# A change to a kernel

A Trainium2 kernel in raw Bass. Each change is traced through the code before it is run; then its result is given, and at the end why.

## The inputs

From the reference program:

~~~python
kernel_name = 'mk_gps_d1_gnn_r8_0d0820'
~~~

The reference program's inputs, by name, type and shape:

~~~text
x: float32 [1250, 512]
src: int32 [40000]
dst: int32 [40000]
L0_gnn_W1: float32 [512, 1024]
L0_gnn_b1: float32 [1024]
L0_gnn_W2: float32 [1024, 512]
L0_gnn_b2: float32 [512]
L0_gnn_eps: float32 [1]
L0_mix_W_qkv: float32 [1536, 512]
L0_mix_W_out: float32 [512, 512]
L0_mix_b_out: float32 [512]
L0_ffn_router_w: float32 [16, 512]
L0_ffn_router_b: float32 [16]
L0_ffn_w1: float32 [16, 256, 512]
L0_ffn_b1: float32 [16, 256]
L0_ffn_w2: float32 [16, 512, 256]
L0_ffn_b2: float32 [16, 512]
~~~

## The kernel

This version passes the check below. Parts that the changes do not touch are left out, as marked.

~~~python
from contextlib import ExitStack
import concourse.bass as bass
from concourse import mybir
P = 128
N = 1250
D = 512
NT = 10
LAST = N - (NT - 1) * P
KD = D // P
HEADS, DH = 8, 64
PAIRS = HEADS // 2
BLOCKS = [(0, 418), (418, 416), (834, 416)]
BW = 418
FC_TILES = [range(0, 3), range(3, 6), range(6, 8), range(8, 10)]
LN_GROUPS = NT // 2
NEEDS = [-(-(o + n) // P) for o, n in BLOCKS]
HID = 1024
KH = HID // P
EDGES = 40000
CE = 125
CP = 80
CJ = 4
NC = CP * CJ
WD = 16
NW = NT * P // WD
WPG = P // WD
WCOL = NT * WD
RING = 2
WBUF = 8
OHW = P + WCOL
RW = max(-(-EDGES * WD // (N * CE)) + 1, 1) * OHW
USUAL = [-(-EDGES * max(0, min(WD, N - w * WD)) // (N * CE)) + 1 for w in range(NW)]
FIRST = [sum(USUAL[:w]) for w in range(NW + 1)]
HALVES = [sorted({0, n // 2}) for n in USUAL]
BEFORE = [sum(len(h) for h in HALVES[:w]) for w in range(NW + 1)]
EXP = 16
DFF = 256
KF = DFF // P
EW = KD * DFF + KF * D
MAXT = 2 * N // P + EXP + 5
EPS = 1e-5
SCALE = DH ** -0.5
CAP = NT * P
XS_ROWS = EXP * CAP + 6 * P
DW = D + 2
YS = N + XS_ROWS
FILLS = [range(i * (XS_ROWS // P) // HEADS * P, (i + 1) * (XS_ROWS // P) // HEADS * P) for i in range(HEADS)]
FAR_DOWN = -3.0e38
WHOLE = 12582912.0
FAR = 1000.0
def layer(nc, x, src, dst, wqkv, wo, bo, gw1, gb1, gw2, gb2, geps, rw, rb, ew, eb1, eb2, out):
    f32r = mybir.dt.float32r
    f32, f16, bf16, i32 = mybir.dt.float32, mybir.dt.float16, mybir.dt.bfloat16, mybir.dt.int32
    ALU = mybir.AluOpType
    ACT = mybir.ActivationFunctionType
    X = mybir.AxisListType.X
    xn_rows = nc.dram_tensor("xn_rows", [NT * P, D], f32, kind="Internal").ap()
    xs = nc.dram_tensor("slots", [XS_ROWS, DW], f32, kind="Internal").ap()
    ys = nc.dram_tensor("expert_rows", [YS + 2 * N, D], f32, kind="Internal").ap()
    with ExitStack() as ctx:
        def sb(name, shape, dt=f32):
            return ctx.enter_context(nc.sbuf_tensor(name, shape, dt))
        def sem(name):
            return ctx.enter_context(nc.semaphore(name))
        SLAB = 198848
        SLAB_AT = -(-nc.sbuf_base // 32) * 32
        arena = sb("arena", [P, SLAB // 4])
        def at(a, shape, parts=P):
            n = 1
            for s in shape:
                n *= s
            v = arena[0:parts, a // 4:a // 4 + n]
            if len(shape) == 2:
                v = v.rearrange("p (a b) -> p a b", b=shape[1])
            if len(shape) == 3:
                v = v.rearrange("p (a b c) -> p a b c", b=shape[1], c=shape[2])
            return v
        def split_tensor(name, a, shape):
            return nc.alloc_sbuf_tensor_at(name, [P] + shape, f32r, offset=SLAB_AT + a, align_bytes=8)
        A_T, RINGB, VALB = 0, 10240, 24576
        XN, RSTT, SET0 = 27216, 47696, 68176
        SETB = 3 * 4 * N + 120
        TMPK = SET0 + SETB
        SET1 = 88416
        NPB = 2
        RSTB = RINGB + 7648
        SPAREB = RSTB + 4 * D
        QT, KT, VT = 117408, 137408, 157888
        XR = VT + 4 * NT * D
        K32, Q32, VAT = SET0, VT, SET1 + 8192
        PROBS = SET0 + 4 * PAIRS * N
# ... lines 92 to 103 left out
        NCP = NC + max(USUAL)
# ... lines 105 to 132 left out
        HB = 3 * P
        h_hi = split_tensor("h_hi", HHI, [KH, HB])
        h_lo = split_tensor("h_lo", HHI + 4 * KH * HB, [KH, HB])
        h_32 = at(HHI + 4 * KH * HB, [KH, HB])
        xr = at(VT + NT * D * 4, [NT, D])
        x2n_t = at(VT + NT * D * 4 - 4096, [2, KD, P])
        x2n = at(XN - 160, [NT, DW])
        E_BASE = 16384 // 4
        def expert_at(e):
            return E_BASE + (EXP - 1 - e) * EW
        S = 4 * (E_BASE + EXP * EW)
        xg = at(S, [2, DW])
        xg_t = at(S + 4128, [2, KD, P])
        hg_t = at(S + 8224, [2, KF, P])
        y_sb = at(S + 10272, [2, D])
        yg = at(4 * E_BASE, [2, NT, D])
        def small(k, *shape):
            return at(640 * k, list(shape))
        logits, prob, tmp, oh1, oh2, rank, gates = (small(k, NT, EXP) for k in range(7))
        red, red2, red3, top_e, sums_red, sums_red2 = (at(4480 + 40 * k, [NT]) for k in range(6))
# ... lines 153 to 157 left out
        tskip = at(9664, [MAXT, EXP])
        gates_t = at(S + 14368, [NT * P], parts=EXP)
        gate_diag = at(5120, [NT, P])
        tile_facts = at(13312, [MAXT, 2])
        facts, row_facts, next_facts = (at(13824 + 64 * k, [2, 2]) for k in range(3))
        dest = at(14080, [2]).bitcast(i32)
        w1_now = at(S + 19488, [2, KD * DFF])
        ident = sb("ident", [P, P])
        spare_col = sb("spare_col", [CE, 2, 1])
        spare_f = sb("spare_f", [CE, 4])
        spare_i = sb("spare_i", [CE, 1], i32)
        bias_b2, bias_bo = sb("bias_b2", [P, D]), sb("bias_bo", [P, D])
        iota16 = sb("iota16", [P, WCOL], f16)
        tri = sb("tri", [P, P], bf16)
        ones = sb("ones", [P, P], bf16)
        mask16 = sb("mask16", [P, NT * EXP], bf16)
        win_idx = sb("win_idx", [CP, NW])
        chunk_idx = sb("chunk_idx", [CP, CJ])
        chunk_neg = sb("chunk_neg", [CP, CJ])
        first5 = sb("first5", [CP, CJ])
        last5 = sb("last5", [CP, CJ])
        mincol = sb("mincol", [NW, 2])
        minrow = sb("minrow", [1, 2 * NW])
        bounds = sb("bounds", [1, NW, 2], i32)
        extras = sb("extras", [1, NW // 2], i32)
        valid = sb("valid", [P, NT])
        einv = sb("einv", [P, EXP])
        thr = sb("thr", [P, NT])
        tidx = sb("tidx", [P, MAXT])
        below = sb("below", [P, EXP, EXP])
        eps_c = sb("eps_c", [P, 1])
        eps1 = sb("eps1", [P, 1])
        b1 = sb("b1", [P, KH])
        rw_sb = sb("rw_sb", [P, KD, EXP])
        rb_sb = sb("rb_sb", [P, EXP])
        b2_sb = sb("b2_sb", [EXP, D])
        eb1_sb = sb("eb1_sb", [P, EXP * KF])
        ebase = sb("ebase", [P, EXP])
        seen = sb("seen", [P, EXP], bf16)
        seen_f = sb("seen_f", [P, EXP])
        tbase = sb("tbase", [P, MAXT], i32)
        stats = sb("stats", [P, NT, 6])
        mv = sb("mv", [P, NT, 2])
        std = sb("std", [P, NT])
        rstd = sb("rstd", [P, NT])
        gate = sb("gate", [P, 2, NT])
        row_ids = sb("row_ids", [P, NT])
        spill = sb("spill", [P, 1])
        slot = sb("slot", [P, 2, NT], i32)
        te = sb("te", [P, MAXT], i32)
        lies_at = sb("lies_at", [P, MAXT], i32)
        npair = sb("npair", [P, 1], i32)
        bank = [ctx.enter_context(nc.psum_tensor(f"bank{i}", [P, 512], f32)) for i in range(8)]
        AV, AW, NB = 4, (5, 7), 6
        def window_at(w):
            return bank[AW[w // 2 % 2]][:, w % 2 * WCOL:w % 2 * WCOL + WCOL]
        x_in = [sem(f"x_in{i}") for i in range(LN_GROUPS)]
        edges_in, bias_in, b1_in, rw_in, rb_in, b2_in, eps_in = (
            sem(s) for s in ("edges_in", "bias_in", "b1_in", "rw_in", "rb_in", "b2_in", "eps_in"))
        wk_in, wq_in, wv_in, w1_in, w2_in, wo_in, eb1_in = (sem(s) for s in ("wk_in", "wq_in", "wv_in", "w1_in", "w2_in", "wo_in", "eb1_in"))
        ew_in = [sem(f"ew_in{e}") for e in range(EXP)]
        zero_filled = sem("zero_filled")
        xpad_ready, zeros_ready, pool_chain, consts_ready = (
            sem(s) for s in ("xpad_ready", "zeros_ready", "pool_chain", "consts_ready"))
        base_ready, bias_ready = sem("base_ready"), sem("bias_ready")
        dve_chain, var_ready, std_ready, xn_ready = (sem(s) for s in ("dve_chain", "var_ready", "std_ready", "xn_ready"))
        xnt_ps, xnt_saved = sem("xnt_ps"), sem("xnt_saved")
        proj_ps, proj_saved = sem("proj_ps"), sem("proj_saved")
        edge_ready, edge_ps, edge_saved, min_ps = (sem(s) for s in ("edge_ready", "edge_ps", "edge_saved", "min_ps"))
        marks_ready, mins_ps, mincol_ready, bounds_ready = (
            sem(s) for s in ("marks_ready", "mins_ps", "mincol_ready", "bounds_ready"))
        onehots_ready, onehots_used = sem("onehots_ready"), sem("onehots_used")
        spare_ready, spare_used, spare_in = sem("spare_ready"), sem("spare_used"), sem("spare_in")
        xn_stored, xn_hi_ready, xn_lo_ready = (sem(n) for n in ("xn_stored", "xn_hi_ready", "xn_lo_ready"))
        base_in = [sem(f"base_in{i}") for i in range(LN_GROUPS)]
        spare_chain, spare_waited = sem("spare_chain"), sem("spare_waited")
        chunks_ready, cols_ready = sem("chunks_ready"), sem("cols_ready")
        window_saved = sem("window_saved")
        neigh_ps, rst_ready, rstt_ps, rstt_saved = (sem(s) for s in ("neigh_ps", "rst_ready", "rstt_ps", "rstt_saved"))
        qk_ps, p0_ready, p1_ready, av_step, av_saved = (
            sem(s) for s in ("qk_ps", "p0_ready", "p1_ready", "av_step", "av_saved"))
        v_saved = sem("v_saved")
        q_split, k_split, proj_rest = sem("q_split"), sem("k_split"), sem("proj_rest")
        out_ps, out_added = sem("out_ps"), sem("out_added")
        w2_hi_ready, w2_lo_ready = sem("w2_hi_ready"), sem("w2_lo_ready")
        wo_hi_ready, wo_lo_ready, o_hi_ready = (sem(n) for n in ("wo_hi_ready", "wo_lo_ready", "o_hi_ready"))
        w1_hi_ready, w1_lo_ready, rst_hi_ready, rst_lo_ready = (
            sem(n) for n in ("w1_hi_ready", "w1_lo_ready", "rst_hi_ready", "rst_lo_ready"))
        hid_ps, hid_hi, hid_lo = sem("hid_ps"), sem("hid_hi"), sem("hid_lo")
        mix_ps, x2_ready = sem("mix_ps"), sem("x2_ready")
        var2_ready, std2_ready, x2n_ready, x2nt_ps, x2nt_saved, logit_ps = (
            sem(s) for s in ("var2_ready", "std2_ready", "x2n_ready", "x2nt_ps", "x2nt_saved", "logit_ps"))
        shifted_ready, exp_ready, mask_ready, rank_ps, slots_ready, route_ready = (
            sem(s) for s in ("shifted_ready", "exp_ready", "mask_ready", "rank_ps", "slots_ready", "route_ready"))
        gates_ready, gt_ps, gt_saved, gb_ps, gb_added = (
            sem(s) for s in ("gates_ready", "gt_ps", "gt_saved", "gb_ps", "gb_added"))
        scattered, w_ready = sem("scattered"), sem("w_ready")
        xg_in = [sem(f"xg_in{i}") for i in range(2)]
        xgt_ps = [sem(f"xgt_ps{i}") for i in range(2)]
        xgt_saved = [sem(f"xgt_saved{i}") for i in range(2)]
        w1_ready = [sem(f"w1_ready{i}") for i in range(2)]
        h_ps = [sem(f"h_ps{i}") for i in range(2)]
        hg_ready = [sem(f"hg_ready{i}") for i in range(2)]
        y_ps = [sem(f"y_ps{i}") for i in range(2)]
        y_saved = [sem(f"y_saved{i}") for i in range(2)]
        y_stored = [sem(f"y_stored{i}") for i in range(2)]
        yg_in = [sem(f"yg_in{i}") for i in range(LN_GROUPS)]
        y_free = [sem(f"y_free{i}") for i in range(2)]
        diag_ready, dest_steps, facts_read, ys_done, res_ready, stored, rows_landed = (
            sem(n) for n in ("diag_ready", "dest_steps", "facts_read", "ys_done", "res_ready", "stored", "rows_landed"))
        def rows(t):
            return LAST if t == NT - 1 else P
        projections = ([(which, 0, b) for b in range(len(BLOCKS)) for which in ("k", "q")]
                       + [(which, p, b) for p in range(1, PAIRS) for which in ("k", "q") for b in range(len(BLOCKS))])
        turned_before = [[t for t in range(NEEDS[b - 1] if b else 0, NEEDS[b])] if (which, p) == ("k", 0) else []
                         for which, p, b in projections]
        NPROJ = len(projections)
        steps = [(p, b, t) for p in range(PAIRS) for b in range(len(BLOCKS)) for t in range(NT)]
        NS = len(steps)
        NM = PAIRS * len(BLOCKS)
        NPRE = NPROJ + NT
        HIGH_FROM = 8
        RAW = 9
        PREP, FROM, EARLY = 4, 8, 16
        EVERY = 1.675
        pe_after, act_after, dve_after = ([[] for _ in range(NPRE + NS)] for _ in range(3))
        def start(w):
            return FROM + w * (NPRE - FROM) / EARLY if w < EARLY else NPRE + (w - EARLY) * EVERY
        summed = []
        def used(made):
            return made + (2 if made >= NPRE - 1 else 1)
        for w in range(NW):
            for k in range(USUAL[w]):
# ... lines 291 to 308 left out
        def load_ys(engine, k):
            engine.wait_ge(ys_done, 1)
            of = ys[YS + k * N:YS + k * N + N, :]
            of_v = of[0:(NT - 1) * P, :].rearrange("(t p) d -> p t d", p=P)
            for i in range(LN_GROUPS):
                last = min(2 * i + 2, NT - 1)
                engine.dma_start(yg[:, k, 2 * i:last, :], of_v[:, 2 * i:last, :]).then_inc(yg_in[i], 16)
            engine.dma_start(yg[0:LAST, k, NT - 1, :], of[(NT - 1) * P:N, :]).then_inc(yg_in[LN_GROUPS - 1], 16)
        @block.sync
        def _(sp):
            xv = x[0:(NT - 1) * P, :].rearrange("(t p) d -> p t d", p=P)
            def tiles_of_x(i, landed):
                sp.dma_start(xr[:, 2 * i:min(2 * i + 2, NT - 1), :],
                             xv[:, 2 * i:min(2 * i + 2, NT - 1), :]).then_inc(landed, 16)
            def columns_of_w(i, landed):
                sp.dma_start(w_qkv[:, (i + 1) % 3, :, :], wqkv[:, :, i * D:(i + 1) * D]).then_inc(landed, 16)
# ... lines 325 to 331 left out
            sp.wait_ge(xpad_ready, 1)
            sp.dma_start(xr[0:LAST, NT - 1, :], x[(NT - 1) * P:N, :]).then_inc(x_in[LN_GROUPS - 1], 16)
            columns_of_w(2, wv_in)
            sp.dma_start(eb1_sb[:, :], eb1.rearrange("(c p) -> p c", p=P),
                         allow_slow_non_contiguous=True).then_inc(eb1_in, 16)
            sp.wait_ge(xn_ready, NT)
            sp.dma_start(xn_rows.rearrange("(t p) d -> p t d", p=P), xn[:, :, :]).then_inc(xn_stored, 16)
# ... lines 339 to 345 left out
            def expert(e):
                sp.dma_start(arena[:, expert_at(e):expert_at(e) + EW], ew[e]).then_inc(ew_in[e], 16)
            def rows_of(i):
                return xs[bass.ds(sp.value_load(tbase[0:1, bass.ds(i, 1)], min_val=0, max_val=XS_ROWS - P), P), :]
            xn_v = xn_rows.rearrange("(t p) d -> p t d", p=P)
            for i in [LN_GROUPS - 1] + list(range(LN_GROUPS - 1)):
                if i == LN_GROUPS - 1:
                    sp.wait_ge(xpad_ready, 2)
                    sp.dma_start(xr[0:LAST, NT - 1, :], x[(NT - 1) * P:N, :]).then_inc(base_in[i], 16)
                tiles_of_x(i, base_in[i])
                sp.dma_start(xn[:, 2 * i:2 * i + 2, :], xn_v[:, 2 * i:2 * i + 2, :]).then_inc(base_in[i], 16)
# ... lines 357 to 365 left out
            def count_expert(e):
                sp.wait_ge(ew_in[e], 16)
                sp.sem_inc(w_ready, 1)
# ... lines 369 to 384 left out
            for t in range(NT):
                sp.wait_ge(res_ready, t + 1)
                sp.dma_start(out[t * P:t * P + rows(t), :], xr[0:rows(t), t, :]).then_inc(stored, 16)
            sp.wait_ge(stored, 16 * NT)
        @block.gpsimd
        def _(pool):
            count = [0]
            def link(ins):
                count[0] += 1
                ins.then_inc(pool_chain, 1)
                pool.wait_ge(pool_chain, count[0])
            link(pool.memset(xr[96:P, NT - 1, :], 0.0))
            pool.sem_inc(xpad_ready, 1)
            link(pool.memset(ident[:, :], 0.0))
# ... lines 399 to 408 left out
            pool.dma_start(eps_c[:, :], geps.partition_broadcast(P)).then_inc(eps_in, 16)
            pool.dma_start(b2_sb[:, :], eb2).then_inc(b2_in, 16)
            link(pool.memset(seen[:, :], 0.0))
            link(pool.memset(seen_f[:, :], 0.0))
# ... lines 413 to 422 left out
            def ramp(t, pattern, base=0, per_partition=0):
                link(pool.iota(t, pattern=pattern, base=base, channel_multiplier=per_partition,
                               allow_small_or_imprecise_dtypes=True))
            ramp(iota16[:, :], [[1, WCOL]])
            ramp(win_idx[:, :], [[1, NW]])
# ... lines 428 to 442 left out
            def split_pair(p):
                pool.wait_ge(proj_saved, min(6 * (p + 1), RAW))
                for hi, lo, of, ready in ((k_hi, k_lo, k_t, k_split), (q_hi, q_lo, q_t, q_split))[:2 - p]:
                    link(pool.tensor_copy(hi[p][:, :], of[:, p, :]))
                    link(pool.tensor_tensor(lo[p][:, :], of[:, p, :], hi[p][:, :].bitcast(f32), ALU.subtract))
                    pool.sem_inc(ready, 1)
            def window_columns(w):
                if w == 0:
                    pool.wait_ge(chunks_ready, 1)
                if w >= WBUF:
                    pool.wait_ge(onehots_ready, BEFORE[w - WBUF + 1])
                n = USUAL[w]
                lo = pool.value_load(bounds[0:1, w, 0:1], min_val=0, max_val=NC - 1)
                to = window_cols[:, w % WBUF, :, 0:n]
                link(pool.tensor_copy(to, edge_cols[:, :, bass.ds(lo, n)]))
                link(pool.tensor_scalar(to[:, 0, :], to[:, 0, :], float(-WCOL * w), None, ALU.add))
                pool.sem_inc(cols_ready, 1)
            pairs, links, chunk = (pool.alloc_register(f"pool_{s}") for s in ("pairs", "links", "chunk"))
            pool.reg_mov(pairs, 0)
            pool.reg_mov(links, 0)
            def link_spare(ins):
                ins.then_inc(spare_chain, 1)
                pool.reg_add(links, links, 1)
                pool.wait_ge(spare_chain, pool.snap(links, min_val=1, max_val=16 * NW * NC))
                pool.sem_inc(spare_waited, 1)
            def spare_chunks(w):
                both = pool.value_load(extras[0:1, w // 2:w // 2 + 1], min_val=0, max_val=2 * NC)
                with pool.If(both > 0):
                    pool.wait_ge(xn_stored, 16)
                    for v in (w, w + 1):
                        spare_window(v)
            def spare_window(w):
                extra = pool.value_load(bounds[0:1, w, 1:2], min_val=0, max_val=NC)
                with pool.If(extra > 0):
                    lo = pool.value_load(bounds[0:1, w, 0:1], min_val=0, max_val=NC - 1)
                    pool.reg_mov(chunk, lo + USUAL[w])
                    code, inside, to, block = (spare_f[:, i:i + 1] for i in range(4))
                    with pool.Fori(0, extra):
                        pool.wait_ge(spare_used, pool.snap(pairs, min_val=0, max_val=NW * NC) + 1)
# ... lines 482 to 490 left out
                        link_spare(pool.tensor_scalar(block, block, -WHOLE, None, ALU.add))
                        link_spare(pool.tensor_scalar(to, block, float(-WD), code, ALU.mult, ALU.add))
                        link_spare(pool.tensor_scalar(code, block, float(P), spare_col[:, 1, :], ALU.mult, ALU.add))
                        link_spare(pool.tensor_copy(spare_i[:, :], code))
                        link_spare(pool.tensor_scalar(to, to, float(1 + w % WPG * WD), inside, ALU.add, ALU.mult))
                        link_spare(pool.tensor_scalar(to, to, -1.0, None, ALU.add))
                        pool.indirect_dma_start(
                            out=spare_rows, out_offset=None, in_=xn_rows,
                            in_offset=bass.IndirectOffsetOnAxis(ap=spare_i[:, :], axis=0)).then_inc(spare_in, 16)
                        pool.tensor_scalar(spare_to, iota16[0:CE, 0:P], to, None, ALU.is_equal).then_inc(spare_ready, 1)
                        pool.reg_add(pairs, pairs, 1)
                        pool.reg_add(chunk, chunk, 1)
# ... lines 503 to 508 left out
            pool.wait_ge(rst_ready, NT)
            link(pool.memset(xr[96:P, NT - 1, :], 0.0))
            pool.sem_inc(xpad_ready, 1)
            for t in (8, 9) + tuple(range(8)):
                r = rows(t)
                pool.wait_ge(base_in[t // 2], 48 if t // 2 == LN_GROUPS - 1 else 32)
                pool.tensor_tensor(xr[0:r, t, :], xr[0:r, t, :], xn[0:r, t, :], ALU.add).then_inc(base_ready, 1)
            pool.wait_ge(zero_filled, 16 * HEADS)
            for t in range(NT):
                pool.wait_ge(slots_ready, 1 + sum(1 for tiles in FC_TILES if tiles[-1] < t))
                for k in range(2):
                    pool.indirect_dma_start(
                        out=xs, out_offset=bass.IndirectOffsetOnAxis(ap=slot[0:rows(t), k, t:t + 1], axis=0),
                        in_=x2n[0:rows(t), t, :], in_offset=None).then_inc(scattered, 16)
            pool.wait_ge(route_ready, 1)
            n = pool.value_load(npair[0:1, 0:1], min_val=1, max_val=(MAXT - 3) // 2)
# ... lines 525 to 536 left out
        def _(act):
            copy = ACT.Copy
            def deviation(i):
                act.wait_ge(var_ready, i + 1)
                act.activation(std[:, 2 * i:2 * i + 2], std[:, 2 * i:2 * i + 2], ACT.Sqrt).then_inc(std_ready, 1)
            def save_turned(t):
                act.wait_ge(xnt_ps, t + 1)
                act.activation(xn_t[:, :, t * P:(t + 1) * P],
                               bank[6 + t % 2][:, :].rearrange("p (k n) -> p k n", k=KD),
                               copy).then_inc(xnt_saved, 1)
# ... lines 547 to 587 left out
            def save_attention(m):
                p, b = m // len(BLOCKS), m % len(BLOCKS)
                o, n = BLOCKS[b]
                act.wait_ge(av_step, NT * (m + 1))
                act.activation(o_hi[p][:, o:o + n], bank[AV][:, 0:n], copy).then_inc(o_hi_ready, 1)
            for s, (p, b, t) in enumerate(steps):
                n = BLOCKS[b][1]
                kt = rows(t)
                if s >= NT and t == 0:
                    save_attention(s // NT - 1)
# ... lines 598 to 621 left out
            def exponents(f):
                tt = slice(FC_TILES[f][0], FC_TILES[f][-1] + 1)
                act.wait_ge(shifted_ready, f + 1)
                act.activation(prob[:, tt, :], logits[:, tt, :], ACT.Exp).then_inc(exp_ready, 1)
# ... lines 626 to 629 left out
            for f, tiles in enumerate(FC_TILES):
# ... lines 631 to 633 left out
                for m in range(KH):
                    if tiles[0] == 0:
                        act.activation(w2_hi[:, m, :], w2[:, m, :], copy).then_inc(w2_hi_ready, 1)
                    act.wait_ge(hid_ps, g + 1)
                    act.activation(h_32[:, m, 0:n], bank[g % 4][:, 0:n], ACT.Relu, bias=b1[:, m:m + 1])
                    act.activation(h_hi[:, m, 0:n], bank[g % 4][:, 0:n], ACT.Relu,
                                   bias=b1[:, m:m + 1]).then_inc(hid_hi, 1)
                    g += 1
                    if tiles[0] and m == 5:
# ... lines 643 to 652 left out
            for tiles in FC_TILES[:-1]:
                for t in tiles:
                    act.wait_ge(gt_ps, t + 1)
                    act.activation(gates_t[:, t * P:(t + 1) * P], bank[t % 2][0:EXP, 0:P], copy).then_inc(gt_saved, 1)
            for a in range(2):
                act.wait_ge(xgt_ps[a], 1)
# ... lines 659 to 663 left out
            with act.Fori(0, n) as j:
                for a in range(2):
                    e = act.value_load(te[0:1, bass.ds(2 * j + a, 1)], min_val=0, max_val=EXP - 1)
                    act.wait_ge(h_ps[a], j + 1)
                    for m in range(KF):
                        ins = act.activation(hg_t[:, a, m, :], bank[a][:, m * P:(m + 1) * P], ACT.Gelu,
                                             bias=eb1_sb[:, bass.ds(e * KF + m, 1)])
                    ins.then_inc(hg_ready[a], 1)
                for a in range(2):
# ... lines 673 to 681 left out
            for t in FC_TILES[-1]:
                act.wait_ge(gt_ps, t + 1)
                act.activation(gates_t[:, t * P:(t + 1) * P], bank[t % 2][0:EXP, 0:P], copy).then_inc(gt_saved, 1)
            load_ys(act, 1)
        @block.vector
        def _(dve):
            count = [0]
            def link(ins):
                count[0] += 1
                ins.then_inc(dve_chain, 1)
                dve.wait_ge(dve_chain, count[0])
            def spread(i):
                dve.wait_ge(x_in[i], 32 if i == LN_GROUPS - 1 else 16)
                if i == LN_GROUPS - 1:
                    dve.wait_ge(xpad_ready, 1)
                for t in (2 * i, 2 * i + 1):
                    ins = dve.bn_stats(stats[:, t, :], xr[:, t, :])
                link(ins)
                for t in (2 * i, 2 * i + 1):
                    ins = dve.bn_aggr(mv[:, t, :], stats[:, t, :])
                link(ins)
                dve.tensor_scalar_add(std[:, 2 * i:2 * i + 2], mv[:, 2 * i:2 * i + 2, 1], EPS).then_inc(var_ready, 1)
            spread(0)
            for i in range(LN_GROUPS):
# ... lines 706 to 709 left out
                for t in (2 * i, 2 * i + 1):
                    dve.tensor_scalar(xn[:, t, :], xr[:, t, :], mv[:, t, 0:1], rstd[:, t:t + 1],
                                      ALU.subtract, ALU.mult).then_inc(xn_ready, 1)
            dve.wait_ge(edges_in, 32)
# ... lines 714 to 793 left out
            def keep_projection_rest(g):
                which, p, b = projections[g]
                o, n = BLOCKS[b]
                hi, lo, scale = (k_hi, k_lo, 1.0) if which == "k" else (q_hi, q_lo, SCALE)
                dve.wait_ge(proj_saved, g + 1)
                dve.scalar_tensor_tensor(out=lo[p][:, o:o + n], in0=bank[g % 5][:, 0:n], scalar=scale,
                                         in1=hi[p][:, o:o + n].bitcast(f32), op0=ALU.mult,
                                         op1=ALU.subtract).then_inc(proj_rest, 1)
# ... lines 802 to 813 left out
            def keep_rest(m):
                p, (o, n) = m // len(BLOCKS), BLOCKS[m % len(BLOCKS)]
                dve.wait_ge(o_hi_ready, m + 1)
                dve.tensor_tensor(o_lo[p][:, o:o + n], bank[AV][:, 0:n], o_hi[p][:, o:o + n].bitcast(f32),
                                  ALU.subtract).then_inc(av_saved, 1)
            for s, (p, b, t) in enumerate(steps):
                n = BLOCKS[b][1]
                kt = rows(t)
                if s >= NT and t == 0:
                    keep_rest(s // NT - 1)
# ... lines 824 to 840 left out
            def add_out(t):
                r = rows(t)
                dve.wait_ge(base_ready, min(t + 3, NT))
                dve.wait_ge(bias_ready, 1)
                link(dve.tensor_tensor(xr[0:r, t, :], xr[0:r, t, :], bias_b2[0:r, :], ALU.add))
                dve.wait_ge(out_ps, t + 1)
                dve.tensor_tensor(xr[0:r, t, :], xr[0:r, t, :], bank[(5 + t) % 8][0:r, :], ALU.add).then_inc(out_added, 1)
            for half, tiles in enumerate((range(0, 4), range(4, 6))):
                for t in tiles:
# ... lines 850 to 857 left out
            def over_e(a, n):
                return a.unsqueeze(2).to_broadcast([P, n, EXP])
            def over_t(a, n):
                return a.unsqueeze(1).to_broadcast([P, n, EXP])
            def pick(f):
                tiles = FC_TILES[f]
# ... lines 864 to 904 left out
            def tally(f):
                tiles = FC_TILES[f]
                mask_v = mask16[:, tiles[0] * EXP:(tiles[-1] + 1) * EXP].rearrange("p (t e) -> p e t", e=EXP)
                link(dve.tensor_reduce(total, mask_v, X, ALU.add))
                link(dve.tensor_tensor(seen_f[:, :], seen_f[:, :], total, ALU.add))
                link(dve.tensor_copy(seen[:, :], seen_f[:, :]))
# ... lines 911 to 926 left out
            for f, tiles in enumerate(FC_TILES):
# ... lines 928 to 943 left out
                for t in tiles:
                    r = rows(t)
                    dve.wait_ge(mix_ps, t + 1)
                    link(dve.tensor_tensor(xr[0:r, t, :], xr[0:r, t, :], bank[4 + t % 2][0:r, :], ALU.add))
                    dve.sem_inc(x2_ready, 1)
                    link(dve.bn_stats(stats[:, t, :], xr[:, t, :]))
                    link(dve.bn_aggr(mv[:, t, :], stats[:, t, :]))
                    dve.tensor_scalar_add(std[:, t:t + 1], mv[:, t, 1:2], EPS).then_inc(var2_ready, 1)
                    dve.wait_ge(std2_ready, t + 1)
                    link(dve.reciprocal(rstd[:, t:t + 1], std[:, t:t + 1]))
                    dve.tensor_scalar(x2n[:, t, 0:D], xr[:, t, :], mv[:, t, 0:1], rstd[:, t:t + 1],
                                      ALU.subtract, ALU.mult).then_inc(x2n_ready, 1)
            pick(len(FC_TILES) - 1)
# ... lines 957 to 972 left out
            dve.tensor_single_scalar(npair[:, :], npair[:, :], 1, op=ALU.arith_shift_right)
            link(dve.tensor_reduce(tsum, tskip, X, ALU.add))
            dve.tensor_scalar(lies_at[:, :], te[:, :], float(-EW), float(expert_at(0)), ALU.mult, ALU.add)
            link(dve.scalar_tensor_tensor(out=tbase[:, :], in0=tidx[:, :], scalar=float(P), in1=tsum,
                                          op0=ALU.mult, op1=ALU.add))
            dve.sem_inc(route_ready, 1)
            dve.tensor_scalar(tile_facts[:, :, 0], te[:, :], -1.0, float(EXP), ALU.mult, ALU.add)
            dve.tensor_scalar(tile_facts[:, :, 1], tbase[:, :], spill[:, 0:1], None, ALU.add)
            weigh(len(FC_TILES) - 1)
            for a in range(2):
                dve.sem_inc(y_saved[a], 1)
                dve.sem_inc(y_free[a], 1)
            def take_w1(a, i):
                e = dve.value_load(te[0:1, bass.ds(i, 1)], min_val=0, max_val=EXP - 1)
                lies = dve.value_load(lies_at[0:1, bass.ds(i, 1)], min_val=expert_at(EXP - 1), max_val=expert_at(0))
                dve.wait_ge(w_ready, e + 1)
                dve.tensor_copy(w1_now[:, a, :], arena[:, bass.ds(lies, KD * DFF)]).then_inc(w1_ready[a], 1)
            for a in range(2):
                take_w1(a, a)
            for t in range(NT):
                ins = dve.tensor_scalar(gate_diag[:, t, :], ident[:, :], gate[:, 1, t:t + 1], None, ALU.mult)
            ins.then_inc(diag_ready, 1)
            n = dve.value_load(npair[0:1, 0:1], min_val=1, max_val=(MAXT - 3) // 2)
            for a in range(2):
                dve.wait_ge(xg_in[a], 16)
            dve.tensor_copy(row_facts, xg[:, :, D:DW]).then_inc(facts_read, 1)
            dve.wait_ge(facts_read, 1)
            with dve.Fori(0, n) as j:
                for a in range(2):
                    dve.wait_ge(xg_in[a], 16 * (j + 2))
                dve.tensor_copy(next_facts, xg[:, :, D:DW]).then_inc(facts_read, 1)
                for a in range(2):
                    dve.wait_ge(h_ps[a], j + 1)
                    take_w1(a, 2 * j + 2 + a)
                for a in range(2):
                    dve.wait_ge(y_free[a], j + 1)
                dve.tensor_copy(facts, tile_facts[:, bass.ds(2 * j, 2), :]).then_inc(dest_steps, 1)
                dve.wait_ge(dest_steps, 5 * j + 1)
                dve.tensor_tensor(facts[:, :, 0], row_facts[:, :, 1], facts[:, :, 0], ALU.not_equal).then_inc(dest_steps, 1)
                dve.wait_ge(dest_steps, 5 * j + 2)
                dve.scalar_tensor_tensor(out=facts[:, :, 0], in0=facts[:, :, 0], scalar=float(N), in1=row_facts[:, :, 0],
                                         op0=ALU.mult, op1=ALU.add).then_inc(dest_steps, 1)
                dve.wait_ge(dest_steps, 5 * j + 3)
                dve.tensor_tensor(dest, facts[:, :, 0], facts[:, :, 1], ALU.max).then_inc(dest_steps, 1)
                dve.wait_ge(dest_steps, 5 * j + 4)
                dve.tensor_copy(row_facts, next_facts).then_inc(dest_steps, 1)
                dve.wait_ge(dest_steps, 5 * j + 5)
                for a in range(2):
                    dve.wait_ge(y_ps[a], j + 1)
                    dve.tensor_copy(y_sb[:, a, :], bank[6 + a][:, :]).then_inc(y_saved[a], 1)
            for t in range(NT):
                r = rows(t)
                dve.wait_ge(yg_in[t // 2], 64 if t // 2 == LN_GROUPS - 1 else 32)
                link(dve.scalar_tensor_tensor(out=xr[0:r, t, :], in0=yg[0:r, 0, t, :], scalar=gate[0:r, 0, t:t + 1],
                                              in1=xr[0:r, t, :], op0=ALU.mult, op1=ALU.add))
                dve.wait_ge(gb_ps, t + 1)
                dve.tensor_tensor(xr[0:r, t, :], xr[0:r, t, :], bank[(2 + t) % 4][0:r, :], ALU.add).then_inc(res_ready, 1)
        @block.tensor
        def _(pe):
            pe.sem_inc(spare_used, 1)
            pe.wait_ge(consts_ready, 1)
            def turn_xn(t):
                pe.wait_ge(xn_ready, t + 1)
                if t >= 2:
                    pe.wait_ge(xnt_saved, t - 1)
                for k in range(KD):
                    ins = pe.transpose(bank[6 + t % 2][:, k * P:(k + 1) * P], xn[:, t, k * P:(k + 1) * P], ident[:, :])
                ins.then_inc(xnt_ps, 1)
            def lay_out_edges(part):
                if part == 0:
                    pe.wait_ge(marks_ready, 1)
                    for a in range(2):
                        ins = pe.transpose(bank[AW[0]][0:NW, a * CP:(a + 1) * CP], marks2[:, a * NW:(a + 1) * NW],
                                           ident[0:CP, 0:CP])
                    ins.then_inc(mins_ps, 1)
                elif part == 1:
                    pe.wait_ge(mincol_ready, 1)
                    for a in range(2):
                        ins = pe.transpose(bank[NB][0:1, a * NW:(a + 1) * NW], mincol[:, a:a + 1], ident[0:NW, 0:NW])
                    ins.then_inc(min_ps, 1)
                elif part == 2:
                    pe.wait_ge(bounds_ready, 1)
                    pe.wait_ge(edge_ready, 2)
                    for bk, of in ((AW[0], lo_f), (NB, val_f)):
                        for jj in range(CJ):
                            ins = pe.transpose(bank[bk][0:CE, jj * CP:(jj + 1) * CP], of[:, jj * CE:(jj + 1) * CE],
                                               ident[0:CP, 0:CP])
                        ins.then_inc(edge_ps, 1)
            pairs = pe.alloc_register("pe_pairs")
            pe.reg_mov(pairs, 0)
            landed = pe.alloc_register("pe_landed")
            pe.reg_mov(landed, 0)
            def product(w, of, at_slot, start, stop):
                return pe.matmul(window_at(w), of[:, at_slot:at_slot + P],
                                 of[:, at_slot + P:at_slot + OHW], start=start, stop=stop, skip_group_check=True)
            def count_pair(w, k):
                if k == 0 and w % 2 == 0 and w >= 4:
                    pe.wait_ge(window_saved, w // 2 - 1)
                if k in HALVES[w]:
                    pe.wait_ge(onehots_ready, BEFORE[w] + HALVES[w].index(k) + 1)
                product(w, ring, w % RING * RW + k * OHW, k == 0, k == USUAL[w] - 1).then_inc(onehots_used, 1)
            def spare_sums(w):
                both = pe.value_load(extras[0:1, w // 2:w // 2 + 1], min_val=0, max_val=2 * NC)
                with pe.If(both > 0):
                    for v in (w, w + 1):
                        extra = pe.value_load(bounds[0:1, v, 1:2], min_val=0, max_val=NC)
                        with pe.If(extra > 0):
                            with pe.Fori(0, extra):
# ... lines 1081 to 1083 left out
                                pe.wait_ge(spare_in, pe.snap(landed, min_val=16, max_val=16 * NW * NC))
                                pe.matmul(bank[NB][:, :], spare_to, spare_rows, start=False, stop=False,
                                          skip_group_check=True).then_inc(spare_used, 1)
            def neighbours(g, t):
                if t == 0:
# ... lines 1089 to 1094 left out
                for x in (xn_hi, xn_lo):
                    ins = pe.matmul(bank[NB][:, :], a_t[:, g % 2, t, :], x[t][:, :], start=(t == 0 and x is xn_hi),
                                    stop=(t == NT - 1 and x is xn_lo), skip_group_check=True)
                if t == NT - 1:
                    ins.then_inc(neigh_ps, 1)
            def turn_sums(g):
                pe.wait_ge(rst_ready, g + 1)
                for k in range(KD):
                    ins = pe.transpose(bank[NB][:, k * P:(k + 1) * P], rst[:, k * P:(k + 1) * P], ident[:, :])
                ins.then_inc(rstt_ps, 1)
            def graph(turn):
                if turn == FROM:
                    pe.wait_ge(edge_saved, 2)
                for what in pe_after[turn]:
                    {"pair": count_pair, "sum": neighbours, "turn": turn_sums}[what[0]](*what[1:])
# ... lines 1110 to 1142 left out
            def scores(s):
                p, b, t = steps[s]
                o, n = BLOCKS[b]
                kt = rows(t)
                if s >= 2:
                    pe.wait_ge(p0_ready, s - 1)
# ... lines 1149 to 1153 left out
                for i, (k, q) in enumerate(terms):
                    for a in range(2):
                        half = slice(DH * a, DH * a + DH)
                        ins = pe.matmul(bank[2 * (s % 2) + a][0:kt, 0:n], k[p][half, t * P:t * P + kt],
                                        q[p][half, o:o + n], start=(i == 0), stop=(i == len(terms) - 1),
                                        tile_position=(DH * a, 0), skip_group_check=True)
                ins.then_inc(qk_ps, 1)
            def values(s):
                p, b, t = steps[s]
                n = BLOCKS[b][1]
                kt = rows(t)
                m = s // NT
                if t == 0 and m >= 1:
# ... lines 1167 to 1169 left out
                for a in range(2):
                    h = 2 * p + a
                    ins = pe.matmul(bank[AV][DH * a:DH * a + DH, 0:n], v_sb[0:kt, t, h * DH:h * DH + DH],
                                    probs[0:kt, s % NPB, a, 0:n], start=(t == 0), stop=(t == NT - 1),
                                    tile_position=(0, DH * a), skip_group_check=True)
                ins.then_inc(av_step, 1)
            for s in range(0, NS, 2):
# ... lines 1177 to 1184 left out
            for t in range(NT):
                r = rows(t)
                pe.wait_ge(av_saved, NM - len(BLOCKS) + sum(1 for o, n in BLOCKS if o < t * P + r))
                if t >= 8:
# ... lines 1189 to 1194 left out
            def mix(t, first, hidden):
                r = rows(t)
                c = (t - first) * P
                if t >= 2:
                    pe.wait_ge(x2_ready, t - 1)
                for m in range(KH):
                    if t == first:
                        pe.wait_ge(hid_lo, hidden + m + 1)
                    for i, (h, w) in enumerate(((h_hi, w2_hi[:, m, :]), (h_lo, w2_hi[:, m, :]), (h_hi, w2_lo[:, m, :]))):
                        ins = pe.matmul(bank[4 + t % 2][0:r, :], h[:, m, c:c + r], w,
                                        start=(m == 0 and i == 0), stop=(m == KH - 1 and i == 2))
                ins.then_inc(mix_ps, 1)
            def turn_x2n(t):
                pe.wait_ge(x2n_ready, t + 1)
                if t:
                    pe.wait_ge(x2nt_saved, t)
                for k in range(KD):
                    ins = pe.transpose(bank[6][:, k * P:(k + 1) * P], x2n[:, t, k * P:(k + 1) * P], ident[:, :])
                ins.then_inc(x2nt_ps, 1)
            def route(t):
                pe.wait_ge(x2nt_saved, t + 1)
                f = sum(1 for tiles in FC_TILES if tiles[-1] < t)
                if f and t == FC_TILES[f][0]:
                    pe.wait_ge(slots_ready, f)
                for k in range(KD):
                    ins = pe.matmul(bank[7][:, t * EXP:(t + 1) * EXP], x2n_t[:, t % 2, k, :], rw_sb[:, k, :],
                                    start=(k == 0), stop=(k == KD - 1))
                ins.then_inc(logit_ps, 1)
            def ranks(f):
                def ahead(to, of, mask, start, stop):
                    return pe.matmul(bank[7][:, to * EXP:(to + 1) * EXP], of[:, :], mask, start=start, stop=stop,
                                     skip_group_check=True)
                tiles = FC_TILES[f]
                masks = [mask16[:, t * EXP:(t + 1) * EXP] for t in tiles]
                pe.wait_ge(mask_ready, f + 1)
                for i, t in enumerate(tiles):
                    ahead(NT + t, ones, seen[:, :], True, False)
                    for mask in masks[:i]:
                        ahead(NT + t, ones, mask, False, False)
                    ins = ahead(NT + t, tri, masks[i], False, True)
                if tiles[-1] == NT - 1:
                    ahead(2 * NT, ones, seen[:, :], True, False)
                    for mask in masks:
                        ins = ahead(2 * NT, ones, mask, False, mask is masks[-1])
                ins.then_inc(rank_ps, 1)
            pe.wait_ge(rst_lo_ready, KD)
# ... lines 1241 to 1273 left out
            route(NT - 2)
            turn_x2n(NT - 1)
            route(NT - 1)
            ranks(len(FC_TILES) - 1)
            def turn_rows(a):
                for k in range(KD):
                    ins = pe.transpose(bank[4 + a][:, k * P:(k + 1) * P], xg[:, a, k * P:(k + 1) * P], ident[:, :])
                ins.then_inc(xgt_ps[a], 1)
            def turn_gates(f):
                pe.wait_ge(gates_ready, f + 1)
                for t in FC_TILES[f]:
                    if t >= 2:
                        pe.wait_ge(gt_saved, t - 1)
                    pe.transpose(bank[t % 2][0:EXP, 0:P], gates[:, t, :], ident[:, :]).then_inc(gt_ps, 1)
            for f in range(len(FC_TILES) - 1):
                turn_gates(f)
            pe.wait_ge(route_ready, 1)
            n = pe.value_load(npair[0:1, 0:1], min_val=1, max_val=(MAXT - 3) // 2)
            pe.wait_ge(x2_ready, NT)
            for a in range(2):
                pe.wait_ge(xg_in[a], 16)
                turn_rows(a)
            with pe.Fori(0, n) as j:
                lies = []
                for a in range(2):
                    pe.wait_ge(w1_ready[a], j + 1)
                    pe.wait_ge(xgt_saved[a], j + 1)
                    for m in range(KF):
                        for k in range(KD):
                            ins = pe.matmul(bank[a][:, m * P:(m + 1) * P],
                                            w1_now[:, a, k * DFF + m * P:k * DFF + m * P + P],
                                            xg_t[:, a, k, :], start=(k == 0), stop=(k == KD - 1),
                                            skip_group_check=True)
                    ins.then_inc(h_ps[a], 1)
                    lies.append(pe.value_load(lies_at[0:1, bass.ds(2 * j + a, 1)], min_val=expert_at(EXP - 1),
                                              max_val=expert_at(0)))
                for a in range(2):
                    pe.wait_ge(xg_in[a], 16 * (j + 2))
                    turn_rows(a)
                for a in range(2):
                    pe.wait_ge(hg_ready[a], j + 1)
                    pe.wait_ge(y_saved[a], j + 1)
                    for k in range(KF):
                        ins = pe.matmul(bank[6 + a][:, :], hg_t[:, a, k, :],
                                        arena[:, bass.ds(lies[a] + KD * DFF + k * D, D)],
                                        start=(k == 0), stop=(k == KF - 1))
                    ins.then_inc(y_ps[a], 1)
            turn_gates(len(FC_TILES) - 1)
            pe.wait_ge(b2_in, 16)
            pe.wait_ge(diag_ready, 1)
            def start_bias(t):
                pe.wait_ge(gt_saved, NT if t >= 2 else t + 1)
                if t >= 4:
                    pe.wait_ge(res_ready, t - 3)
                pe.matmul(bank[(2 + t) % 4][0:rows(t), :], gates_t[:, t * P:t * P + rows(t)], b2_sb[:, :],
                          start=True, stop=False, skip_group_check=True)
            for t in range(3):
                start_bias(t)
            for t in range(NT):
                r = rows(t)
                pe.wait_ge(yg_in[t // 2], 64 if t // 2 == LN_GROUPS - 1 else 32)
                pe.matmul(bank[(2 + t) % 4][0:r, :], gate_diag[0:r, t, 0:r], yg[0:r, 1, t, :],
                          start=False, stop=True, skip_group_check=True).then_inc(gb_ps, 1)
                if t + 3 < NT:
                    start_bias(t + 3)
def kernel(x, src, dst, L0_gnn_W1, L0_gnn_b1, L0_gnn_W2, L0_gnn_b2, L0_gnn_eps, L0_mix_W_qkv, L0_mix_W_out,
           L0_mix_b_out, L0_ffn_router_w, L0_ffn_router_b, L0_ffn_w1, L0_ffn_b1, L0_ffn_w2, L0_ffn_b2):
    import numpy as np
    import concourse.bacc as bacc
    from concourse.bass_utils import run_bass_kernel_spmd
    def by_partition(w):
        w = np.asarray(w)
        return np.ascontiguousarray(w.reshape(-1, P, w.shape[1]).transpose(1, 0, 2))
    w1t = np.asarray(L0_ffn_w1).transpose(0, 2, 1).reshape(EXP, KD, P, DFF).transpose(0, 2, 1, 3).reshape(EXP, P, -1)
    w2t = np.asarray(L0_ffn_w2).transpose(0, 2, 1).reshape(EXP, KF, P, D).transpose(0, 2, 1, 3).reshape(EXP, P, -1)
    arrays = {
        "x": x, "src": src, "dst": dst,
        "wqkv": by_partition(np.asarray(L0_mix_W_qkv).T), "wo": by_partition(np.asarray(L0_mix_W_out).T),
        "bo": L0_mix_b_out, "gw1": by_partition(L0_gnn_W1), "gb1": np.asarray(L0_gnn_b1).reshape(KH, P).T,
        "gw2": by_partition(L0_gnn_W2), "gb2": L0_gnn_b2, "geps": L0_gnn_eps,
        "rw": by_partition(np.asarray(L0_ffn_router_w).T), "rb": L0_ffn_router_b,
        "ew": np.concatenate([w1t, w2t], axis=2), "eb1": np.asarray(L0_ffn_b1).reshape(-1), "eb2": L0_ffn_b2,
    }
    arrays = {f"in_{k}": np.ascontiguousarray(a) for k, a in arrays.items()}
    nc = bacc.Bacc("TRN2", target_bir_lowering=False, num_devices=1)
    args = [nc.dram_tensor(k, a.shape, mybir.dt.from_np(a.dtype), kind="ExternalInput").ap() for k, a in arrays.items()]
    out = nc.dram_tensor("out", (N, D), mybir.dt.float32, kind="ExternalOutput").ap()
    layer(nc, *args, out)
    r = run_bass_kernel_spmd(nc, [arrays], core_ids=[0])
    return r.results[0]["out"]
~~~

## The check

Each version is built for the chip and then run in the instruction-level simulator with its race detector on. The run must end, and the outputs must be finite and agree with the reference within bounds. A version can fail by a data race, a semaphore race, a deadlock, NaN or inf, wrong values, a read of memory that it has not written, or a refusal by the build. The simulator fills memory that was never written with NaN and refuses most reads of bytes that still belong to an earlier tile.

## Change 1, to the kernel above

~~~diff
--- before.py
+++ after.py
@@ -209,6 +209,7 @@
         npair = sb("npair", [P, 1], i32)
         bank = [ctx.enter_context(nc.psum_tensor(f"bank{i}", [P, 512], f32)) for i in range(8)]
         AV, AW, NB = 4, (5, 7), 6
+        SUM_BANK = (0, 1, 0, 1, 6, 7, 2, 3, 6, 7)
         def window_at(w):
             return bank[AW[w // 2 % 2]][:, w % 2 * WCOL:w % 2 * WCOL + WCOL]
         x_in = [sem(f"x_in{i}") for i in range(LN_GROUPS)]
@@ -1020,13 +1021,18 @@
                 for a in range(2):
                     dve.wait_ge(y_ps[a], j + 1)
                     dve.tensor_copy(y_sb[:, a, :], bank[6 + a][:, :]).then_inc(y_saved[a], 1)
+            for t in range(4):
+                dve.wait_ge(gb_ps, t + 1)
+                dve.tensor_tensor(xr[:, t, :], xr[:, t, :], bank[(t + 2) % 4][:, :], ALU.add).then_inc(gb_added, 1)
+            dve.wait_ge(gb_added, 4)
             for t in range(NT):
                 r = rows(t)
                 dve.wait_ge(yg_in[t // 2], 64 if t // 2 == LN_GROUPS - 1 else 32)
                 link(dve.scalar_tensor_tensor(out=xr[0:r, t, :], in0=yg[0:r, 0, t, :], scalar=gate[0:r, 0, t:t + 1],
                                               in1=xr[0:r, t, :], op0=ALU.mult, op1=ALU.add))
-                dve.wait_ge(gb_ps, t + 1)
-                dve.tensor_tensor(xr[0:r, t, :], xr[0:r, t, :], bank[(2 + t) % 4][0:r, :], ALU.add).then_inc(res_ready, 1)
+                dve.wait_ge(gb_ps, 4 + t + 1)
+                dve.tensor_tensor(xr[0:r, t, :], xr[0:r, t, :], bank[SUM_BANK[t]][0:r, :],
+                                  ALU.add).then_inc(res_ready, 1)
         @block.tensor
         def _(pe):
             pe.sem_inc(spare_used, 1)
@@ -1321,21 +1327,25 @@
             turn_gates(len(FC_TILES) - 1)
             pe.wait_ge(b2_in, 16)
             pe.wait_ge(diag_ready, 1)
-            def start_bias(t):
+            def bias(t, to, alone):
+                return pe.matmul(bank[to][0:rows(t), :], gates_t[:, t * P:t * P + rows(t)], b2_sb[:, :],
+                                 start=True, stop=alone, skip_group_check=True)
+            for t in range(4):
                 pe.wait_ge(gt_saved, NT if t >= 2 else t + 1)
-                if t >= 4:
-                    pe.wait_ge(res_ready, t - 3)
-                pe.matmul(bank[(2 + t) % 4][0:rows(t), :], gates_t[:, t * P:t * P + rows(t)], b2_sb[:, :],
-                          start=True, stop=False, skip_group_check=True)
-            for t in range(3):
-                start_bias(t)
+                bias(t, (t + 2) % 4, True).then_inc(gb_ps, 1)
+            pe.wait_ge(gb_added, 4)
+            for t in range(4, 8):
+                bias(t, SUM_BANK[t], False)
             for t in range(NT):
                 r = rows(t)
                 pe.wait_ge(yg_in[t // 2], 64 if t // 2 == LN_GROUPS - 1 else 32)
-                pe.matmul(bank[(2 + t) % 4][0:r, :], gate_diag[0:r, t, 0:r], yg[0:r, 1, t, :],
-                          start=False, stop=True, skip_group_check=True).then_inc(gb_ps, 1)
-                if t + 3 < NT:
-                    start_bias(t + 3)
+                if 2 <= t < 4:
+                    pe.wait_ge(res_ready, t - 1)
+                pe.matmul(bank[SUM_BANK[t]][0:r, :], gate_diag[0:r, t, 0:r], yg[0:r, 1, t, :],
+                          start=(t < 4), stop=True, skip_group_check=True).then_inc(gb_ps, 1)
+                if 8 <= t + 2 < NT:
+                    pe.wait_ge(res_ready, t - 1)
+                    bias(t + 2, SUM_BANK[t + 2], False)
 def kernel(x, src, dst, L0_gnn_W1, L0_gnn_b1, L0_gnn_W2, L0_gnn_b2, L0_gnn_eps, L0_mix_W_qkv, L0_mix_W_out,
            L0_mix_b_out, L0_ffn_router_w, L0_ffn_router_b, L0_ffn_w1, L0_ffn_b1, L0_ffn_w2, L0_ffn_b2):
     import numpy as np
~~~

### Trace

1. The diff, in order.
 - `SUM_BANK = (0, 1, 0, 1, 6, 7, 2, 3, 6, 7)`: a Python tuple giving a PSUM bank per row tile.
 - DVE, after the expert loop: four new adds of `bank[(t + 2) % 4]` into `xr[:, t, :]`, each incrementing `gb_added`, then a wait for 4.
 - DVE, final loop: the `gb_ps` threshold rises by 4, and the bank read becomes `SUM_BANK[t]`.
 - PE: `start_bias` becomes `bias(t, to, alone)`. Tiles 0 to 3 are bias-only groups that increment `gb_ps`, followed by a wait on `gb_added`. Tiles 4 to 7 get their bias early.
 - PE, final loop: new `res_ready` waits, `start=(t < 4)`, and a late bias for tiles 8 and 9.

2. Names and shapes.
 `SUM_BANK` sits in `layer` beside `AV, AW, NB`, so both engine closures see it. `gb_added` is already created in the `gates_ready, gt_ps, ...` list, and no printed line of the earlier version waits on it or increments it. The left-out lines cannot be inspected for it. Each bias output is at most [128, 512] fp32, which is one bank of 2 KiB. Each new DVE add has one PSUM and one SBUF input, with fp32 output in SBUF, so it is legal. Tiles 0 to 3 have 128 rows, so `xr[:, t, :]` without a row slice is right.

3. First biases against earlier users of banks 2, 3, 0, 1.
 `bias(0)` writes bank 2 and `bias(1)` writes bank 3, after `gt_saved` 1 and 2. The old `start_bias(0)` and `start_bias(1)` used those same banks at the same point under the same waits, so their earlier readers are ordered as they were.
 `bias(2)` writes bank 0. Could ACT still be copying the gate transposes of tiles 8 or 9 from banks 0 and 1? The wait is `gt_saved` at `NT` = 10, and each increment rides on a copy. All ten copies are therefore done. Bank 1 for `bias(3)`, where the old code had used a later trip, is covered by the same wait. The Gelu readers of banks 0 and 1 ended earlier still, because PE waited on `hg_ready[a]` in the last loop trip.

4. DVE side of the first four.
 `gb_ps` is incremented by each of the four bias matmuls, so the waits for 1, 2, 3, 4 match tiles 0, 1, 2, 3 in banks 2, 3, 0, 1, the banks PE used. The last writer of `xr` for those tiles before this is the `link`-ed add in the mix loop, which was waited on through `dve_chain`. The later `scalar_tensor_tensor` reads `xr` tile 0 after `dve.wait_ge(gb_added, 4)`, so the read after write on one engine has its semaphore.

5. Is the removal of the old `res_ready` wait in `start_bias` replaced everywhere a bank is reused?
 Banks 6 and 7 held `y_ps` results. In the last trip DVE reads them in `tensor_copy(y_sb[:, a, :], bank[6 + a])`, and PE no longer reaches a `y_saved` wait after that trip. What stops `bias(4, 6)` overwriting during that copy? PE waits for `gb_added` 4. Those increments belong to DVE instructions that come after both copies. The Trainium skill's PSUM and TensorE pages say the queue is strict FIFO, and its VectorE page says that the next op does not start until the pipe empties; the VectorE page's exception, for a next op not held, concerns an earlier start, not a completion overtaking. The kernel also relies on completion order on DVE: in `spread` only the second `bn_stats` increments, yet both results are then consumed. The order copy, add, increment, PE write holds.
 Banks 2 and 3 for `bias(6)` and `bias(7)`: their readers were the first two new adds, covered by `gb_added` 4.

6. PE final loop by hand.
 - t = 0: bank 0 with `start=True`; its previous content was `bias(2)`, read before `gb_added` reached 4. `gb_ps` becomes 5.
 - t = 1: bank 1, likewise after `bias(3)`; `gb_ps` 6.
 - t = 2: bank 0 again, after `res_ready` ≥ 1, carried by DVE's add of tile 0 out of bank 0.
 - t = 3: bank 1 after `res_ready` ≥ 2, which is tile 1's read.
 - t = 4, 5: banks 6 and 7, `start=False`, adding onto `bias(4)` and `bias(5)`.
 - t = 6: bank 2; then the condition `8 <= 8 < 10` holds, and PE waits for `res_ready` ≥ 5, i.e. tile 4 read out of bank 6, before `bias(8, 6)`.
 - t = 7: bank 3; then `res_ready` ≥ 6, tile 5 read from bank 7, before `bias(9, 7)`.
 - t = 8, 9: accumulate in banks 6 and 7.
 No two open groups share a bank: while 6, 7, 2, 3 hold biases, the started groups touch only 0 and 1. The PSUM page's warning, that a second `first_mm` clears the other group's bits, is not triggered.

7. Does a partial sum lose its `has_written` bits or cover different rows?
 `bias(9)` and its matmul both use 98 rows, the other tiles 128, so each accumulate covers the partitions its start wrote. Tiles 0 to 3 start afresh, since their bias already sits in `xr`. Each tile receives bias once, expert row 0 once on DVE, and expert row 1 once through `gate_diag`. Only the order of fp32 additions changes for four tiles.

8. Semaphore counts on DVE.
 Final-loop waits are 5 + t: 5 for tile 0, 9 for tile 4, 14 for tile 9. PE's total is 4 + 10 = 14. `res_ready` still goes from 1 to 10, as SP's output loop expects. `gb_ps` is raised by PE alone, `gb_added` and `res_ready` by DVE alone, so no two engines' increments can satisfy one threshold.

9. Could the two engines block each other?
 PE stops at `gb_added` 4, which needs only `gb_ps` 4 and DVE leaving its loop. Leaving needs the last `y_ps`, issued earlier on PE. `diag_ready` comes before the DVE loop, as does the last `weigh` call; the body of `weigh` is not fully shown, but its place is unchanged. ACT makes `gt_saved` before `load_ys(act, 1)`, so the bias phase does not wait for `yg`. At t = 6 PE needs `res_ready` 5, requiring `gb_ps` 9, raised at t = 4. At t = 2 it needs tile 0, whose `gb_ps` 5 was already issued. No cycle appears.

10. Operands in SBUF.
 `gates_t` spans bytes 161824 to 166944, while `yg` spans 16384 to 57344, so an early bias does not meet the landing rows. `xr` starts at 178368, clear of `w1_now`, which ends at 175136. `b2_in` and `diag_ready` are still awaited, and the tile 4 to 9 biases inherit `gt_saved` = 10 from tile 2's wait on the same queue.

11. Weighing.
 No fault is found. The riskiest new access is `bias(4, 6)` writing bank 6 after DVE's last `y_sb` copy; `pe.wait_ge(gb_added, 4)` closes it. Remaining doubt lies in a hidden use of `gb_added`. The forecast is that this version will pass.

Verdict before the run: it passes the check (chance of passing: 91 in 100).

### Result

The version passed the check. It also gave the right result on a Trainium2 chip.

## Why change 1 passed

A near version failed with a data race:

~~~text
PsumBankConflict: PSUM bank conflict (core 0): Activation READ(bank0) and the earlier PE WRITE(bank0) both use PSUM bank 0, partitions 0-31, and nothing orders them: the earlier instruction is PE instruction #3125 and engine Activation is only synchronized with PE instructions through #3123.
Prior Instruction I-22808 :  PE Matmult wait:S[gt_saved]>=1 out=[dt.float32@bank0_set:[[512, 128], [1, 512]]] in=[dt.float32@b2_sb_set:[[512, 16], [1, 512]], dt.float32@arena_set+40456:[[49712, 16], [1, 128]]] start_tensor_calc=True stop_tensor_calc=True tile_size=(32, 128) tile_position=(0, 0)  update:S[gb_ps]++1
[cut]
~~~

From that version to this one:

~~~diff
--- before.py
+++ after.py
@@ -1024,5 +1024,5 @@
             for t in range(4):
                 dve.wait_ge(gb_ps, t + 1)
-                dve.tensor_tensor(xr[:, t, :], xr[:, t, :], bank[t][:, :], ALU.add).then_inc(gb_added, 1)
+                dve.tensor_tensor(xr[:, t, :], xr[:, t, :], bank[(t + 2) % 4][:, :], ALU.add).then_inc(gb_added, 1)
             dve.wait_ge(gb_added, 4)
             for t in range(NT):
@@ -1333,5 +1333,5 @@
             for t in range(4):
                 pe.wait_ge(gt_saved, NT if t >= 2 else t + 1)
-                bias(t, t, True).then_inc(gb_ps, 1)
+                bias(t, (t + 2) % 4, True).then_inc(gb_ps, 1)
             pe.wait_ge(gb_added, 4)
             for t in range(4, 8):
~~~

The delicate place is the start of the bias-only groups, just after `turn_gates(len(FC_TILES) - 1)`. That call transposes the gates of tiles 8 and 9 into `bank[t % 2]`, banks 0 and 1, and ACT then copies them into `gates_t`.

The first two biases wait only for `gt_saved` 1 and 2, met long before those copies. They are safe because `bias(t, (t + 2) % 4, True)` sends them to banks 2 and 3. The biases of tiles 2 and 3 do enter banks 0 and 1, but after `pe.wait_ge(gt_saved, NT if t >= 2 else t + 1)`, that is `gt_saved` 10, when all ten copies are done.

The near version used `bias(t, t, True)`. Its tile 0 bias, waiting on `S[gt_saved]>=1`, wrote `bank0_set` as PE instruction #3125, while Activation was synchronized only through #3123. The message, as cut here, prints the PE instruction but not the text of the ACT one; likely it is the copy of tile 8's gates. Only the bank index, on PE and on DVE, differs between the versions.

The rule is in the message and on the PSUM page: two engines on one bank and quadrant must be ordered. The page says the hardware raises `PSUM_COLLISION` instead of stalling. The near version on a chip: not run.

The trace in hindsight. Step 5 cites the strict FIFO queue: the PSUM and TensorE pages state that. Step 3 decided it: it asked whether ACT could still be copying tiles 8 or 9 from banks 0 and 1, and closed that with the `gt_saved` wait at 10, with tiles 0 and 1 in banks 2 and 3. The near version's message shows that hazard.

Step 11 ranked `bias(4, 6)` as riskiest instead; its order through `gb_added` 4 also held.

The recounts agree: `gb_ps` totals 14, `res_ready` 5 and 6 guard the biases of tiles 8 and 9, and `gates_t` spans 161824 to 166944.

The doubt over a hidden use of `gb_added` rested on left-out lines; no semaphore race was reported. Step 9 rested on `weigh` only for its place.

To carry over. When matmuls that start new groups are moved or given other PSUM banks, check for each one which engine last read that bank and whether the wait value in force for that very trip covers that read, not just a later trip's value.
